# A change to a kernel

A Trainium2 kernel in Tile for eight cores. Each change is traced through the code before it is run; then its result is given, and at the end why.

## The inputs

From the reference program:

~~~python
kernel_name = 'mk_vit_tower_postln_d1_tok_img1024_r4_1adfb1'
~~~

The reference program's inputs, by name, type and shape, before any split over the cores:

~~~text
x: bfloat16 [64, 3, 96, 96]
L0_tok_ln1_g: bfloat16 [768]
L0_tok_ln1_b: bfloat16 [768]
L0_tok_W_proj: bfloat16 [768, 256]
L0_tok_b_proj: bfloat16 [256]
L0_tok_ln2_g: bfloat16 [256]
L0_tok_ln2_b: bfloat16 [256]
L0_tok_cls_token: bfloat16 [1, 1, 256]
L0_tok_pos_emb: bfloat16 [1, 37, 256]
L0_attn_Wq: bfloat16 [256, 256]
L0_attn_bq: bfloat16 [256]
L0_attn_Wk: bfloat16 [256, 256]
L0_attn_bk: bfloat16 [256]
L0_attn_Wv: bfloat16 [256, 256]
L0_attn_bv: bfloat16 [256]
L0_attn_Wo: bfloat16 [256, 256]
L0_attn_bo: bfloat16 [256]
L0_ffn_W_qkv: bfloat16 [256, 768]
L0_ffn_b_qkv: bfloat16 [768]
L0_ffn_W_gate: bfloat16 [256, 8]
L0_ffn_b_gate: bfloat16 [8]
L0_ffn_W_experts: bfloat16 [8, 256, 256]
L0_ffn_b_experts: bfloat16 [8, 256]
~~~

## The kernel

This version passes the check below.

~~~python
import numpy as np
import ml_dtypes
import concourse.bass as bass
import concourse.tile as tile
from concourse import mybir
BF = mybir.dt.bfloat16
F32 = mybir.dt.float32
ALU = mybir.AluOpType
ACT = mybir.ActivationFunctionType
AX = mybir.AxisListType
NWARM = 6
LAG = 5.0
def input_shard_spec():
    return {"x": (("core_a", "core_b", "hbm"), None, None, None)}
def _consts():
    c = np.zeros((128, 128 + 5 * 74 + 2), np.float32)
    for p in range(128):
        c[p, 498 + (p // 16) % 2] = 1.0
    c[:, :128] = np.eye(128)
    for u, base in enumerate((0, 64)):
        for j in range(37):
            c[base + j, 128 + (2 * u) * 74 + j] = 1.0
            c[base + j, 128 + (2 * u + 1) * 74 + 37 + j] = 1.0
    for j in range(74):
        c[j % 37, 128 + 4 * 74 + j] = 1.0
        c[37 + (j % 37 == 0), 128 + 4 * 74 + j] = 1.0
    return c.astype(ml_dtypes.bfloat16)
def kernel(tc, ins, outs):
    nc = tc.nc
    out = outs[0]
    V, S, P, T, Y = nc.vector, nc.scalar, nc.gpsimd, nc.tensor, nc.sync
    cst_d = nc.inline_tensor(_consts(), "cst_tab")
    from contextlib import ExitStack
    es = ExitStack()
    with es:
        W = es.enter_context(tc.sbuf_pool(name="wts", bufs=1))
        wk = es.enter_context(tc.sbuf_pool(name="work", bufs=2))
        ps = es.enter_context(tc.psum_pool(name="ps", bufs=4))
        def bank(q):
            return ps.tile([128, 512], F32, name=f"ps{q}", tag=f"ps{q}", bufs=(3, 3, 1)[q])
        X3 = W.tile([72, 2, 1536], BF, name="X3")
        Wr = W.tile([128, 2, 3, 256], BF, name="Wr")
        g1 = W.tile([128, 6], BF, name="g1")
        b1 = W.tile([128, 6], BF, name="b1")
        cst = W.tile([128, 128 + 372], BF, name="cst")
        x = ins["x"]
        ones = W.tile([128, 128], BF, name="ones")
        V.memset(ones[:], 1.0)
        warm = W.tile([128, 512], BF, name="warm")
        V.memset(warm[:], 0.0)
        wb = bank(1)
        for _ in range(NWARM):
            T.matmul(wb[:], ones[:], warm[:], start=True, stop=True)
        GB = W.tile([128, 6, 96], BF, name="GB")
        V.memset(GB[:], 0.0)
        xv = x[:, :, :, :].rearrange("(q b) c (h ph) w -> q (b c h) (ph w)", q=2, ph=16)
        Y.dma_start(out=X3[:, 0, :], in_=xv[0])
        S.dma_start(out=cst[:], in_=cst_d[:, :])
        S.dma_start(out=Wr[:].rearrange("p f c e -> p f (c e)"),
                    in_=ins["L0_tok_W_proj"][:, :].rearrange("(f p c) e -> p f (c e)", f=2, c=3))
        S.preload_act_table_set("natural_log_exp_and_others")
        Y.dma_start(out=g1[:].rearrange("p (f c) -> p f c", f=2),
                    in_=ins["L0_tok_ln1_g"][:].rearrange("(f p c) -> p f c", f=2, c=3), allow_slow_non_contiguous=True)
        Y.dma_start(out=X3[:, 1, :], in_=xv[1])
        Y.dma_start(out=b1[:].rearrange("p (f c) -> p f c", f=2),
                    in_=ins["L0_tok_ln1_b"][:].rearrange("(f p c) -> p f c", f=2, c=3), allow_slow_non_contiguous=True)
        ident = cst[:, 0:128]
        sel = [cst[:, 128 + 74 * i:128 + 74 * (i + 1)] for i in range(4)]
        araw = []
        for n in ("Wq", "Wk", "Wv", "Wo"):
            t = W.tile([128, 2, 256], BF, name="raw" + n)
            Y.dma_start(out=t[:], in_=ins["L0_attn_" + n][:, :].rearrange("(o p) i -> p o i", p=128))
            araw.append(t)
        ROWS = W.tile([128, 4, 256], BF, name="ROWS")
        V.memset(ROWS[:], 0.0)
        bprow, bqrow, bq2row, borow = [ROWS[:, i, :] for i in range(4)]
        bgrow = W.tile([128, 8], BF, name="bgrow")
        V.memset(bgrow[:], 0.0)
        BE = W.tile([128, 256], BF, name="BE")
        V.memset(BE[:], 0.0)
        GPr = W.tile([39, 512], BF, name="GPr")
        V.memset(GPr[:], 0.0)
        P.dma_start(out=bprow[0:1], in_=ins["L0_tok_b_proj"][:].unsqueeze(0))
        P.dma_start(out=GPr[37:38, 0:256], in_=ins["L0_tok_ln2_g"][:].unsqueeze(0))
        P.dma_start(out=GPr[0:37, 256:512], in_=ins["L0_tok_pos_emb"][0])
        P.dma_start(out=GPr[37:38, 256:512], in_=ins["L0_tok_ln2_b"][:].unsqueeze(0))
        P.dma_start(out=GPr[38:39, 256:512], in_=ins["L0_tok_cls_token"][0])
        Y.dma_start(out=bqrow[0:1], in_=ins["L0_attn_bq"][:].unsqueeze(0))
        Y.dma_start(out=borow[0:1], in_=ins["L0_attn_bo"][:].unsqueeze(0))
        bvc = W.tile([128, 2], BF, name="bvc")
        Y.dma_start(out=bvc[:], in_=ins["L0_attn_bv"][:].rearrange("(o p) -> p o", p=128), allow_slow_non_contiguous=True)
        Wf = W.tile([128, 2, 768], BF, name="Wf")
        Y.dma_start(out=Wf[:], in_=ins["L0_ffn_W_qkv"][:, :].rearrange("(o p) i -> p o i", p=128))
        Y.dma_start(out=bq2row[0:1], in_=ins["L0_ffn_b_qkv"][0:256].unsqueeze(0))
        Wg = W.tile([128, 2, 8], BF, name="Wg")
        Y.dma_start(out=Wg[:], in_=ins["L0_ffn_W_gate"][:, :].rearrange("(o p) i -> p o i", p=128), allow_slow_non_contiguous=True)
        Y.dma_start(out=bgrow[0:1], in_=ins["L0_ffn_b_gate"][:].unsqueeze(0))
        Y.dma_start(out=BE[0:8, :], in_=ins["L0_ffn_b_experts"][:, :])
        Y.dma_start(out=BE[8:9, :], in_=ins["L0_ffn_b_qkv"][512:768].unsqueeze(0))
        We = W.tile([128, 8, 2, 256], BF, name="We")
        for e in range(0, 8, 2):
            Y.dma_start(out=We[:, e:e + 2].rearrange("p e o f -> p (e o) f"),
                        in_=ins["L0_ffn_W_experts"][e:e + 2].rearrange("e (o p) f -> p (e o) f", p=128))
        XT = [W.tile([128, 6, 2, 74], BF, name=f"XT{q}") for q in range(2)]
        for q in range(2):
            V.memset(XT[q][:, :, :, 0:74:37], 0.0)
        eps5 = W.tile([128, 1], F32, name="eps5")
        V.memset(eps5[:], 1e-5)
        R = W.tile([96, 4, 74], BF, name="R")
        P.memset(R[64:96], 1.0)
        e32 = W.tile([96, 96], BF, name="e32")
        P.memset(e32[:], 0.0)
        P.memset(e32[0:1, 32:33], 1.0)
        e32c = W.tile([96, 1], BF, name="e32c")
        P.memset(e32c[:], 0.0)
        P.memset(e32c[32:33, :], 1.0)
        g1f = W.tile([128, 6], F32, name="g1f")
        mask = W.tile([128, 2], F32, name="mask")
        P.tensor_copy(mask[:], cst[:, 498:500])
        Wr6 = Wr[:].rearrange("p f c e -> p (f c) e")
        vps, epsvs = [None, None], [None, None]
        Wp = W.tile([128, 6, 256], BF, name="Wp")
        CB = W.tile([96, 256], BF, name="CB")
        Xw = [W.tile([72, 6, 256], BF, name=f"Xw{q}") for q in range(2)]
        SQ = [W.tile([128, 6, 148], BF, name=f"sq{q}") for q in range(2)]
        XF = [t[:].rearrange("p j u t -> p j (u t)") for t in XT]
        def x_windows(q):
            V.tensor_copy(Xw[q][:].rearrange("p w (a r) -> p w a r", a=16), X3[:, q, :].rearrange("p (a w r) -> p w a r", a=16, w=6))
        def x_transpose(q):
            tiles = []
            for f in range(2):
                t = bank(q)
                tb = t[:, 0:216].bitcast(BF)
                for w in range(6):
                    T.transpose(tb[:, w * 72:(w + 1) * 72], Xw[q][:, w, f * 128:(f + 1) * 128], ident[0:72, 0:72])
                tiles.append(tb)
            return tiles
        def x_evac(q, tiles):
            for f in range(2):
                src_ = tiles[f].rearrange("p (w b c h) -> p c b h w", w=6, b=4, c=3)
                dst_ = XT[q][:, 3 * f:3 * f + 3].rearrange("p c u (b t) -> p c (u b) t", b=2)[:, :, :, 1:37].rearrange("p c b (h w) -> p c b h w", w=6)
                (V.tensor_copy, S.copy)[f](dst_, src_)
            xa, sa = XF[q], SQ[q]
            V.tensor_tensor(sa[:, 0:3], xa[:, 0:3], xa[:, 0:3], op=ALU.mult)
            S.square(sa[:, 3:6], xa[:, 3:6])
        def x_sums(q):
            sp = bank(q)
            for k in range(2):
                for j in range(6):
                    T.matmul(sp[0:64, k * 148:(k + 1) * 148], ones[:, 0:64], (XF[q], SQ[q])[k][:, j, :],
                             start=(j == 0), stop=(j == 5))
            return sp
        def x_stats(q, sp):
            Rq = R[:, 2 * q:2 * q + 2, :].rearrange("p a b -> p (a b)")
            m2 = wk.tile([64, 148], F32, name="m2")
            S.activation(m2[:], sp[0:64, 0:148], ACT.Square, scale=1.0 / 768)
            V.tensor_scalar(Rq[0:32], sp[0:32, 0:148], 1.0 / 768, None, op0=ALU.mult)
            var = wk.tile([64, 148], F32, name="var")
            V.scalar_tensor_tensor(var[:], sp[0:64, 148:296], 1.0 / 768, m2[:], op0=ALU.mult, op1=ALU.subtract)
            lnv = wk.tile([64, 148], F32, name="lnv")
            S.activation(lnv[32:64], var[32:64], ACT.Ln, bias=eps5[32:64])
            S.activation(Rq[32:64], lnv[32:64], ACT.Exp, scale=0.5)
        def x_proj(q):
            vps[q] = [bank(q)[0:74, 0:256] for _ in range(2)]
            for pr in range(2):
                for j in range(6):
                    T.matmul(vps[q][pr], XT[q][:, j, pr, :], Wp[:, j, :], start=(j == 0), stop=False)
        def x_bias(q):
            for pr in range(2):
                T.matmul(vps[q][pr], R[:, 2 * q + pr, :], CB[:], start=False, stop=True)
            stp = bank(q)
            for u in range(2):
                T.matmul(stp[0:74, u:u + 1], R[:, 2 * q + u, :], e32c[:], start=True, stop=True)
            epsv = wk.tile([74, 2], F32, name="epsv")
            S.activation(epsv[:], stp[0:74, 0:2], ACT.Square, scale=float(np.sqrt(1e-5)))
            epsvs[q] = epsv
        WqT = W.tile([128, 2, 256], BF, name="WqT")
        WkT = W.tile([128, 2, 256], BF, name="WkT")
        WvT = W.tile([128, 2, 256], BF, name="WvT")
        WoT = W.tile([128, 2, 256], BF, name="WoT")
        GP = W.tile([74, 512], BF, name="GP")
        G2, PB = GP[:, 0:256], GP[:, 256:512]
        boB = W.tile([74, 256], BF, name="boB")
        bvb = W.tile([128, 2, 74], BF, name="bvb")
        P.tensor_copy(bvb[:], bvc[:].unsqueeze(2).broadcast_to([128, 2, 74]))
        ones2 = W.tile([128, 148], BF, name="ones2")
        P.memset(ones2[:], 1.0)
        def prep_w(wi, q):
            pt = bank(q)
            ptb = pt[:, 0:256].bitcast(BF).rearrange("p (i o) -> p i o", i=2)
            for it in range(2):
                for o in range(2):
                    T.transpose(ptb[:, it, o * 128:(o + 1) * 128], araw[wi][:, o, it * 128:(it + 1) * 128], ident)
            S.copy([WqT, WkT, WvT, WoT][wi][:], ptb)
        def prep_gp(q):
            gp = bank(q)
            T.matmul(gp[0:74, :], cst[0:39, 424:498], GPr[:], start=True, stop=True)
            S.copy(GP[:], gp[0:74, :])
        def prep_bo(q):
            pb = bank(q)
            for it in range(2):
                T.matmul(pb[0:74, 0:256], bvb[:, it, :], WoT[:, it, :], start=(it == 0), stop=False)
            T.matmul(pb[0:74, 0:256], ones[:, 0:74], borow[:], start=False, stop=True)
            S.copy(boB[:], pb[0:74, 0:256])
        ET = mybir.EngineType
        class LN:
            def __init__(self, dst, src, eps):
                self.dst, self.src, self.eps = dst, src, eps
            def stats(self):
                st = wk.tile([74, 2, 6], F32, name="st", bufs=4)
                self.mv = wk.tile([74, 2, 2], F32, name="mv", bufs=4)
                for u in range(2):
                    V.bn_stats(st[:, u], self.src[u])
                for u in range(2):
                    V.bn_aggr(self.mv[:, u], st[:, u])
            def rstd(self):
                mv = self.mv
                l = wk.tile([74, 2], F32, name="l", bufs=4)
                self.rs = rs = wk.tile([74, 2], F32, name="rs", bufs=4)
                if self.eps is None:
                    S.activation(l[:], mv[:, :, 1], ACT.Ln, bias=eps5[0:74])
                else:
                    V.tensor_tensor(l[:], mv[:, :, 1], self.eps, op=ALU.add)
                    S.activation(l[:], l[:], ACT.Ln)
                S.activation(rs[:], l[:], ACT.Exp, scale=-0.5)
            def apply(self):
                rs, mv = self.rs, self.mv
                nm = wk.tile([74, 1], F32, name="nmr", bufs=4)
                V.scalar_tensor_tensor(nm[:], mv[:, 1, 0:1], -1.0, rs[:, 1:2], op0=ALU.mult, op1=ALU.mult)
                V.tensor_scalar(self.dst[0], self.src[0], mv[:, 0, 0:1], rs[:, 0:1], op0=ALU.subtract, op1=ALU.mult)
                S.activation(self.dst[1], self.src[1], ACT.Identity, scale=rs[:, 1:2], bias=nm[:])
        def transpose_to(dst, src, q):
            t = bank(q)
            tb = t[:, 0:148].bitcast(BF).rearrange("p (u f q) -> p u f q", u=2, f=2)
            for u in range(2):
                for ft in range(2):
                    T.transpose(tb[:, u, ft, :], src[:, u, ft * 128:(ft + 1) * 128], ident[0:74, 0:74])
            S.copy(dst, tb)
        h_tm = W.tile([74, 4, 256], BF, name="h_tm")
        hres = W.tile([74, 4, 256], BF, name="hres")
        hT = W.tile([128, 4, 2, 74], BF, name="hT")
        h2 = W.tile([74, 4, 256], BF, name="h2")
        h2T = W.tile([128, 4, 2, 74], BF, name="h2T")
        fin = [W.tile([74, 256 + 8 * (i == 3)], BF, name=f"fin{i}") for i in range(4)]
        P.memset(fin[3][:, 256:264], 0.0)
        RZ = [W.tile([128, 2, 2, 16], F32, name=f"RZ{q}") for q in range(2)]
        PAD = 32
        half1 = W.tile([128, 101], BF, name="half1")
        P.memset(half1[:], 0.0)
        P.memset(half1[0:37, 0:64], 1.0)
        P.memset(half1[64:101, 64:101], 1.0)
        def order(later, earlier):
            tc.add_manual_dep(later.ins, earlier.ins.name, mybir.DependencyInfo(mybir.DependencyClass.NoSync, mybir.DependencyReason.DATA), reason="psum bank")
        class Attn:
            def __init__(self, li, xT, wq, wk_, wv, bq):
                self.li, self.xT, self.wq, self.wk, self.wv, self.bq = li, xT, wq, wk_, wv, bq
                self.V = W.tile([128, 4, 16, 17], BF, name=f"V{li}")
                P.memset(self.V[:, :, :, 16:17], 1.0)
                self.Pt = []
                for q in range(2):
                    t = W.tile([128, 1184 + PAD], BF, name=f"Pt{li}{q}")
                    P.memset(t[:, 1184:], 1.0)
                    self.Pt.append(t)
                self.QK = [W.tile([128, 6, 2, 74], BF, name=f"QK{li}{q}") for q in range(2)]
                self.A = [[W.tile([128, 256], BF, name=f"A{li}{q}{a}") for a in range(2)] for q in range(2)]
                self.sb, self.bk = [None, None], [None, None]
            def qk(self, q):
                xq, QK = self.xT[:, 2 * q:2 * q + 2], self.QK[q]
                t = bank(q)
                for ft in range(2):
                    for it in range(2):
                        T.matmul(t[:, ft * 148:(ft + 1) * 148].rearrange("p (u c) -> p u c", u=2), self.wk[:, it, ft * 128:(ft + 1) * 128],
                                 xq[:, :, it, :], start=(it == 0), stop=(it == 1))
                S.copy(QK[:, 2:6:3].rearrange("p s u c -> p s (u c)"), t[:, 0:296].rearrange("p (s c) -> p s c", s=2))
                tq = []
                for ft in range(2):
                    o_ = bank(q)[:, 0:148]
                    tq.append(o_)
                    T.matmul(o_, self.bq[:, ft * 128:(ft + 1) * 128], ones2[:], start=True, stop=False)
                    for it in range(2):
                        T.matmul(o_.rearrange("p (u c) -> p u c", u=2), self.wq[:, it, ft * 128:(ft + 1) * 128], xq[:, :, it, :], start=False, stop=(it == 1))
                for ft, par in ((0, 0), (1, 1), (1, 0), (0, 1)):
                    o_ = QK[:, 3 * ft + par].rearrange("p u c -> p (u c)")
                    if par == 0:
                        V.tensor_scalar(o_, tq[ft], mask[:, 0:1], None, op0=ALU.mult)
                    else:
                        S.mul(o_, tq[ft], mask[:, 1:2])
            def v(self, q):
                xq = self.xT[:, 2 * q:2 * q + 2]
                t = bank(2)
                for u in range(2):
                    for it in range(2):
                        T.matmul(t[0:64, u * 256:(u + 1) * 256], xq[:, u, it, 0:64], self.wv[:, it, :], start=(it == 0), stop=(it == 1))
                    for it in range(2):
                        T.matmul(t[64:101, u * 256:(u + 1) * 256], xq[:, u, it, 37:74], self.wv[:, it, :], start=(it == 0), stop=(it == 1))
                V.tensor_copy(self.V[0:101, 2 * q:2 * q + 2, :, 0:16], t[0:101].rearrange("p (u h d) -> p u h d", u=2, h=16))
            @staticmethod
            def place(i, u, ft):
                return (i, (u * 2 + ft) * 74) if i < 3 else (ft, 296 + u * 74)
            def score(self, q, i, u, ft, D):
                sb, QK, last = self.sb[q], self.QK[q], D is None
                r = slice(32 * i, 32 * i + 32)
                b_, o_ = self.place(i, u, ft)
                c = slice(o_, o_ + 74)
                d = slice((u * 2 + ft) * 74, (u * 2 + ft) * 74 + 74)
                mm = []
                mm.append(T.matmul(sb[b_][0:64, c], QK[r, 3 * ft + 2, u, 0:64],
                                   QK[r, 3 * ft:3 * ft + 2, u, 0:37], start=True, stop=last, tile_position=(32 * i, 0)))
                if not last:
                    mm.append(T.matmul(sb[b_][0:64, c], half1[:, 0:64], D[i][:, d], start=False, stop=True, tile_position=(0, 0)))
                mm.append(T.matmul(sb[b_][64:101, c], QK[r, 3 * ft + 2, u, 37:74],
                                   QK[r, 3 * ft:3 * ft + 2, u, 37:74], start=True, stop=last, tile_position=(32 * i, 64)))
                if not last:
                    mm.append(T.matmul(sb[b_][64:101, c], half1[:, 64:101], D[i][:, d], start=False, stop=True, tile_position=(0, 64)))
                return mm
            def scores(self, q, D=None):
                sb = self.sb[q] = [bank(q) for _ in range(3)]
                first = []
                for ft in range(2):
                    for u in range(2):
                        for i in range(3):
                            first += self.score(q, i, u, ft, D)
                for p_ in first[:-1]:
                    order(first[-1], p_)
                seen = wk.tile([128, 1], F32, name="seen")
                rd = V.tensor_copy(seen[64:65], sb[2][64:65, 295:296])
                for ft in range(2):
                    for u in range(2):
                        for s_ in self.score(q, 3, u, ft, D):
                            tc.add_manual_dep(s_.ins, rd.ins.name, mybir.DependencyInfo(mybir.DependencyClass.Sync, mybir.DependencyReason.DATA), reason="psum bank")
            def exps(self, q):
                for b_ in (2, 0, 1):
                    n = 444 if b_ < 2 else 296
                    S.activation(self.Pt[q][0:101, b_ * 444:b_ * 444 + n], self.sb[q][b_][0:101, 0:n], ACT.Exp, scale=0.25)
            def row_max(self, q):
                QK, D = self.QK[q], []
                idq = wk.tile([128, 37], BF, name="idq", bufs=1)
                V.tensor_tensor(idq[:], ident[:, 0:37], ident[:, 64:101], op=ALU.add)
                for i in range(4):
                    r = slice(32 * i, 32 * i + 32)
                    t = bank(q)
                    for g in range(8):
                        u, ft, par = g // 4, (g // 2) % 2, g % 2
                        T.matmul(t[0:64, g * 37:(g + 1) * 37], QK[r, 3 * ft + par, u, 0:64],
                                 QK[r, 3 * ft + 2, u, 0:37], start=True, stop=True, tile_position=(32 * i, 0))
                        T.matmul(t[64:101, g * 37:(g + 1) * 37], QK[r, 3 * ft + par, u, 37:74],
                                 QK[r, 3 * ft + 2, u, 37:74], start=True, stop=True, tile_position=(32 * i, 64))
                    mx = wk.tile([128, 8], F32, name="mx")
                    V.tensor_reduce(mx[0:101], t[0:101, 0:296].rearrange("p (g k) -> p g k", g=8), axis=AX.X, op=ALU.max)
                    V.tensor_scalar(mx[0:101], mx[0:101], -1.0, None, op0=ALU.mult)
                    d = wk.tile([128, 296], BF, name=f"D{i}", bufs=1)
                    P.memset(d[:], 0.0)
                    V.tensor_tensor(d[0:101].rearrange("p (g k) -> p g k", g=8), mx[0:101].unsqueeze(2).broadcast_to([101, 8, 37]),
                                    idq[0:101].unsqueeze(1).broadcast_to([101, 8, 37]), op=ALU.mult)
                    D.append(d)
                return D
            def pv(self, q):
                Pt = self.Pt[q]
                bk = self.bk[q] = [bank(q), bank(q)]
                for i in range(4):
                    for ft in range(2):
                        for par in range(2):
                            h = 8 * ft + 2 * i + par
                            for ab in range(2):
                                for u in range(2):
                                    kb, M = 64 * ab, (64, 37)[u]
                                    b_, o_ = self.place(i, u, ft)
                                    off = b_ * 444 + o_ + par * 37
                                    T.matmul(bk[ab][64 * u:64 * u + M, h * 17:h * 17 + 17], Pt[kb:kb + 37, off:off + M],
                                             self.V[kb:kb + 37, 2 * q + u, h, :], start=True, stop=True, tile_position=(kb, 64 * u))
            def norm(self, q):
                for ab in range(2):
                    ov = self.bk[q][ab][:, 0:272].rearrange("p (h d) -> p h d", h=16)
                    rz = RZ[q][0:101, self.li, ab]
                    V.reciprocal(rz, ov[0:101, :, 16])
                    V.tensor_tensor(self.A[q][ab][0:101, :].rearrange("p (h d) -> p h d", h=16), ov[0:101, :, 0:16],
                                    rz.unsqueeze(2).broadcast_to([101, 16, 16]), op=ALU.mult)
        at1 = Attn(0, hT, WqT, WkT, WvT, bqrow)
        at2 = Attn(1, h2T, Wf[:, :, 0:256], Wf[:, :, 256:512], Wf[:, :, 512:768], bq2row)
        Cs = [W.tile([74, 2, 128], BF, name=f"C{q}") for q in range(2)]
        for q in range(2):
            P.memset(Cs[q][:], 0.0)
            P.memset(Cs[q][:, :, 8:9], 1.0)
        class Stream:
            def __init__(self, q):
                self.q = q
                self.sl = slice(2 * q, 2 * q + 2)
                self.aT = W.tile([128, 2, 2, 74], BF, name=f"aT{q}")
                self.zn = W.tile([74, 2, 256], BF, name=f"zn{q}")
                self.xs = W.tile([128, 8, 2, 148], BF, name=f"xs{q}")
                self.Cb = W.tile([128, 9, 148], BF, name=f"Cb{q}")
            def e_stats(self):
                self.ln = LN([self.zn[:, 0], self.zn[:, 1]], vps[self.q], epsvs[self.q][:])
                self.ln.stats()
            def ln_rstd(self):
                self.ln.rstd()
            def ln_apply(self):
                self.ln.apply()
            def e_h(self):
                zn, hq = self.zn, h_tm[:, self.sl, :]
                V.tensor_tensor(zn[:], zn[:], G2.unsqueeze(1).broadcast_to([74, 2, 256]), op=ALU.mult)
                V.tensor_tensor(hq, zn[:], PB.unsqueeze(1).broadcast_to([74, 2, 256]), op=ALU.add)
            def e_res(self):
                hq = h_tm[:, self.sl, :]
                P.tensor_tensor(hres[:, self.sl, :], hq, boB[:].unsqueeze(1).broadcast_to([74, 2, 256]), op=ALU.add)
            def e_T(self):
                transpose_to(hT[:, self.sl], h_tm[:, self.sl, :], self.q)
            def sel_T(self):
                q, A = self.q, at1.A[self.q]
                t = bank(q)
                tv = t[:, 0:296].rearrange("p (u f q) -> p u f q", u=2, f=2)
                for u in range(2):
                    for ft in range(2):
                        for ab in range(2):
                            T.matmul(tv[:, u, ft, :], A[ab][0:101, ft * 128:(ft + 1) * 128], sel[2 * u + ab][0:101], start=(ab == 0), stop=(ab == 1))
                S.copy(self.aT[:], tv)
            def res(self):
                self.r_ = [bank(self.q)[0:74, 0:256] for _ in range(2)]
                for u in range(2):
                    T.matmul(self.r_[u], ident[0:74, 0:74], hres[:, 2 * self.q + u, :], start=True, stop=False)
            def wo(self):
                for u in range(2):
                    for it in range(2):
                        T.matmul(self.r_[u], self.aT[:, u, it, :], WoT[:, it, :], start=False, stop=(it == 1))
                self.ln = LN([h2[:, 2 * self.q + u, :] for u in range(2)], self.r_, None)
            def ln_stats(self):
                self.ln.stats()
            def h2_T(self):
                transpose_to(h2T[:, self.sl], h2[:, self.sl, :], self.q)
            def g_logits(self):
                q = self.q
                lg = bank(2)
                self.lv = lg[0:74, 0:16].rearrange("p (u e) -> p u e", u=2)
                for u in range(2):
                    for it in range(2):
                        T.matmul(self.lv[:, u], h2T[:, 2 * q + u, it, :], Wg[:, it, :], start=(it == 0), stop=False)
                    T.matmul(self.lv[:, u], ones[:, 0:74], bgrow[:], start=False, stop=True)
            def g_soft(self):
                lv = self.lv
                m8 = wk.tile([74, 2, 8], F32, name="m8")
                nm = wk.tile([74, 2], F32, name="nm")
                ex = wk.tile([74, 2, 8], F32, name="ex")
                sm = wk.tile([74, 2], F32, name="sm")
                em = wk.tile([74, 2, 8], F32, name="em")
                for u in range(2):
                    V.max(m8[:, u], lv[:, u])
                V.tensor_scalar(nm[:], m8[:, :, 0], -1.0, None, op0=ALU.mult)
                for u in range(2):
                    S.activation(ex[:, u], lv[:, u], ACT.Exp, bias=nm[:, u:u + 1], accum_out=sm[:, u:u + 1])
                self.m8, self.ex, self.sm, self.em = m8, ex, sm, em
            def g_comb(self):
                lv, m8, ex, sm, em = self.lv, self.m8, self.ex, self.sm, self.em
                V.reciprocal(sm[:], sm[:])
                for u in range(2):
                    V.scalar_tensor_tensor(em[:, u], lv[:, u], m8[:, u, 1:2], ex[:, u], op0=ALU.is_ge, op1=ALU.mult)
                for u in range(2):
                    V.tensor_scalar(Cs[self.q][:, u, 0:8], em[:, u], sm[:, u:u + 1], None, op0=ALU.mult)
            def g_bcast(self, half):
                C, e0, n = Cs[self.q], 4 * half, 4 + half
                cbp = bank(2)[:, 0:n * 74].bitcast(BF)
                for k in range(n):
                    for u in range(2):
                        e = e0 + k
                        w_ = C[:, u, e:e + 1].broadcast_to([74, 128]) if e < 8 else C[:, u]
                        T.transpose(cbp[:, (2 * k + u) * 74:(2 * k + u + 1) * 74], w_, ident[0:74, 0:74])
                S.copy(self.Cb[:, e0:e0 + n], cbp.rearrange("p (e c) -> p e c", c=148))
            def g_xs(self, half):
                es = slice(4 * half, 4 * half + 4)
                for ft in range(2):
                    V.tensor_tensor(self.xs[:, es, ft].rearrange("p e (u t) -> p e u t", u=2), self.Cb[:, es].rearrange("p e (u t) -> p e u t", u=2),
                                    h2T[:, self.sl, ft].unsqueeze(1).broadcast_to([128, 4, 2, 74]), op=ALU.mult)
            def check(self):
                q = self.q
                rz = RZ[q][0:101].rearrange("p l a h -> p (l a h)")
                big = wk.tile([128, 64], F32, name="big")
                bad = wk.tile([128, 64], BF, name="bad")
                P.tensor_scalar(big[0:101], rz, 1e-30, 1e30, op0=ALU.is_lt, op1=ALU.mult)
                P.tensor_tensor(bad[0:101], big[0:101], rz, op=ALU.add)
                t = bank(q)
                T.matmul(t[0:74, 0:64], ones[0:101, 0:74], bad[0:101], start=True, stop=True)
                m = wk.tile([74, 8], F32, name="m")
                V.max(m[:], t[0:74, 0:64])
                V.tensor_scalar(fin[3][:, 256 + q:257 + q], m[:, 0:1], 1e20, None, op0=ALU.is_ge)
            def again(self):
                self.safe(at1)
                self.res()
                self.sel_T()
                self.wo()
                self.ln_stats()
                self.ln_rstd()
                self.ln_apply()
                self.h2_T()
                self.safe(at2)
                self.g_logits()
                self.g_soft()
                self.g_comb()
                for u in range(2):
                    self.g_bcast(u)
                    self.g_xs(u)
                self.moe(0)
                self.moe(1)
                self.moe_sum()
                self.o_T()
                self.ln_stats()
                self.ln_rstd()
                self.ln_apply()
            def safe(self, a):
                q = self.q
                a.qk(q)
                a.v(q)
                D = a.row_max(q)
                a.scores(q, D)
                a.exps(q)
                a.pv(q)
                a.norm(q)
            def moe(self, half):
                q = self.q
                if half == 0:
                    self.fm = bank(q)
                fm = self.fm
                if half == 1:
                    for ft in range(2):
                        fs = slice(ft * 128, (ft + 1) * 128)
                        T.matmul(fm[:, ft * 148:(ft + 1) * 148], BE[:, fs], self.Cb[:, 8, :], start=False, stop=False)
                for e in range(4 * half, 4 * half + 4):
                    for it in range(2):
                        for ft in range(2):
                            fs = slice(ft * 128, (ft + 1) * 128)
                            T.matmul(fm[:, ft * 148:(ft + 1) * 148], We[:, e, it, fs], self.xs[:, e, it, :], start=(e + it + ft == 0), stop=False)
            def moe_sum(self):
                q, fm = self.q, self.fm
                self.xo = wk.tile([128, 2, 2, 74], BF, name="xo")
                for u in range(2):
                    for ft in range(2):
                        fs = slice(ft * 128, (ft + 1) * 128)
                        for ab in range(2):
                            T.matmul(fm[:, (ft * 2 + u) * 74:(ft * 2 + u + 1) * 74], at2.A[q][ab][0:101, fs], sel[2 * u + ab][0:101],
                                     start=False, stop=(u + ft + ab == 3))
                V.tensor_tensor(self.xo[:], fm[:, 0:296].rearrange("p (f u t) -> p f u t", f=2, u=2), h2T[:, self.sl].rearrange("p u f t -> p f u t"), op=ALU.add)
            def o_T(self):
                rb = [bank(self.q)[0:74, 0:128].bitcast(BF) for _ in range(2)]
                for u in range(2):
                    for ft in range(2):
                        T.transpose(rb[u][:, ft * 128:(ft + 1) * 128], self.xo[:, ft, u, :], ident)
                self.ln = LN([fin[2 * self.q + u][:, 0:256] for u in range(2)], rb, None)
        every = [W.tile([74, 8, 256 + 8 * (i == 3)], BF, name=f"every{i}") for i in range(4)]
        ov = out[:, :, :].rearrange("(r a two) t e -> a (two t) r e", r=8, two=2)
        def gather(q):
            mine = range(2 * q, 2 * q + 2)
            with tc.collective(replica_groups=[list(range(8))], shared_outs=[every[i][:] for i in mine], sems=2) as cc:
                inc = [cc.remote_dma_broadcast_einops(every[i][:], fin[i][:], remote_sem=cc.sems[i % 2], repeat="R p f -> S p R f") for i in mine]
                for i in mine:
                    cc.wait_inc(cc.sems[i % 2], inc[i % 2], acquire=[every[i][:]])
            for i in mine:
                (Y, (Y, S)[q])[i % 2].dma_start(out=ov[i], in_=every[i][:, :, 0:256])
        st = [Stream(q) for q in range(2)]
        def steps(q, t):
            s = st[q]
            L = []
            def add(dt, fn, *a):
                L.append((t + dt, q, fn, a))
            add(0.0, s.e_stats)
            add(1.0, s.ln_rstd)
            add(1.7, s.ln_apply)
            add(2.4, s.e_h)
            add(3.2, s.e_T)
            for a, b in ((at1, 4.1), (at2, 14.4)):
                add(b, a.qk, q)
                add(b + 0.7, a.v, q)
                add(b + 1.5, a.scores, q)
                add(b + 2.4, a.exps, q)
                add(b + 3.0, a.pv, q)
                add(b + 4.4, a.norm, q)
            add(5.5, s.e_res)
            add(8.4, s.res)
            add(9.5, s.sel_T)
            add(10.4, s.wo)
            add(11.2, s.ln_stats)
            add(12.2, s.ln_rstd)
            add(12.9, s.ln_apply)
            add(13.5, s.h2_T)
            add(14.5, s.g_logits)
            add(15.1, s.g_soft)
            add(15.9, s.g_comb)
            add(16.2, s.g_bcast, 0)
            add(16.3, s.g_xs, 0)
            add(16.4, s.g_bcast, 1)
            add(16.5, s.g_xs, 1)
            add(19.0, s.check)
            add(17.5, later, s.moe, 0)
            add(17.5, later, s.moe, 1)
            add(20.6, s.moe_sum)
            add(22.9, s.o_T)
            add(23.5, s.ln_stats)
            add(24.5, s.ln_rstd)
            add(25.2, s.ln_apply)
            add(25.8, gather, q)
            sl = slice(2 * q, 2 * q + 2)
            add(0.1, fill, XF[q][:, 0:3, :], 2)
            add(0.1, fill, SQ[q][:, 3:6, :], 2)
            add(0.1, fill, Wp[:, 0:2, :], 2)
            add(4.0, fill, hT[:, sl], 2)
            add(5.8, fill, at1.QK[q][:, 3:6], 2)
            add(7.0, fill, at1.Pt[q][0:101, 0:512], 2)
            add(7.0, fill, at1.Pt[q][0:101, 672:1184], 2)
            add(9.0, fill, at1.A[q][1][0:101, :], 3)
            add(10.0, fill, s.aT[:], 8)
            add(14.2, fill, h2T[:, sl], 2)
            add(16.0, fill, at2.QK[q][:, 3:6], 2)
            add(17.2, fill, at2.Pt[q][0:101, 0:512], 2)
            add(17.2, fill, at2.Pt[q][0:101, 672:1184], 2)
            if q == 0:
                add(18.9, fill, at2.A[q][1][0:101, :], 4)
            return L
        def now(fn, *a):
            fn(*a)
        def later(fn, *a):
            with tc.high_priority(-50000):
                fn(*a)
        fl = ps.tile([128, 512], F32, name="fill", tag="fill", bufs=1)
        def fill(dep, n):
            k, m = dep.shape[0], dep.shape[1]
            parts = [dep[:, j] for j in range(m)] if len(dep.shape) > 2 else [dep[:, 0:m // 2], dep[:, m // 2:m]]
            with tc.high_priority(-100000):
                for _ in range(n):
                    for p_ in parts:
                        T.matmul(fl[:, 0:p_.free_size()], ones[0:k, :], p_, start=True, stop=True)
        with tc.manual_schedule(engines={ET.PE, ET.DVE, ET.Activation}):
            x_windows(0)
            t0 = x_transpose(0)
            S.copy(g1f[:], g1[:])
            x_evac(0, t0)
            x_windows(1)
            sp0 = x_sums(0)
            t1 = x_transpose(1)
            S.mul(GB[:, :, 0:1], g1[:].unsqueeze(2), -1.0)
            S.copy(GB[:, :, 32:33], b1[:].unsqueeze(2))
            x_stats(0, sp0)
            cb = bank(1)
            T.matmul(cb[0:96, 0:256], e32[:], bprow[0:96], start=True, stop=False)
            for j in range(6):
                V.tensor_scalar(Wp[:, j, :], Wr6[:, j, :], g1f[:, j:j + 1], None, op0=ALU.mult)
                T.matmul(cb[0:96, 0:256], GB[:, j, :], Wr6[:, j, :], start=False, stop=(j == 5))
            S.copy(CB[:], cb[0:96, 0:256])
            x_proj(0)
            x_evac(1, t1)
            x_bias(0)
            prep_gp(2)
            sp1 = x_sums(1)
            x_stats(1, sp1)
            x_proj(1)
            x_bias(1)
        L = steps(0, 0.0) + steps(1, LAG)
        L += [(1.2, 0, prep_w, (0, 0)), (1.8, 0, prep_w, (1, 0)), (3.3, 0, prep_w, (2, 0)), (5.0, 0, prep_w, (3, 1)), (5.2, 0, prep_bo, (1,))]
        for _, _, fn, a in sorted(L, key=lambda x: x[0]):
            fn(*a)
        flag = W.tile([1, 1], mybir.dt.int32, name="flag")
        V.tensor_reduce(flag[:], every[3][0:1, :, 256:258], axis=AX.XY, op=ALU.max)
        fl = nc.values_load(flag[:], min_val=0, max_val=1)
        with tc.If(fl == 1, preferred_fallthrough_block=False):
            for q in range(2):
                st[q].again()
            for q in range(2):
                gather(q)
~~~

## The check

Each version is built for the chip and then run in the instruction-level simulator with its race detector on. The run must end, and the outputs must be finite and agree with the reference within bounds. A version can fail by a data race, a semaphore race, a deadlock, NaN or inf, wrong values, a read of memory that it has not written, or a refusal by the build. The simulator fills memory that was never written with NaN and refuses most reads of bytes that still belong to an earlier tile. Tile gives a tile its slot at its first write; tiles of one tag take their slots in the order in which the code first writes them, while other ready work may be reordered; a deadlock over slots is found when the kernel is built.

## Change 1, to the kernel above

~~~diff
--- before.py
+++ after.py
@@ -222,7 +222,7 @@
                 else:
                     V.tensor_tensor(l[:], mv[:, :, 1], self.eps, op=ALU.add)
                     S.activation(l[:], l[:], ACT.Ln)
-                S.activation(rs[:], l[:], ACT.Exp, scale=-0.5)
+                self.rs_op = S.activation(rs[:], l[:], ACT.Exp, scale=-0.5)
             def apply(self):
                 rs, mv = self.rs, self.mv
                 nm = wk.tile([74, 1], F32, name="nmr", bufs=4)
@@ -328,10 +328,12 @@
                     for u in range(2):
                         for s_ in self.score(q, 3, u, ft, D):
                             tc.add_manual_dep(s_.ins, rd.ins.name, mybir.DependencyInfo(mybir.DependencyClass.Sync, mybir.DependencyReason.DATA), reason="psum bank")
-            def exps(self, q):
+            def exps(self, q, after=None):
                 for b_ in (2, 0, 1):
                     n = 444 if b_ < 2 else 296
-                    S.activation(self.Pt[q][0:101, b_ * 444:b_ * 444 + n], self.sb[q][b_][0:101, 0:n], ACT.Exp, scale=0.25)
+                    ex = S.activation(self.Pt[q][0:101, b_ * 444:b_ * 444 + n], self.sb[q][b_][0:101, 0:n], ACT.Exp, scale=0.25)
+                    if after is not None and b_ != 2:
+                        order(ex, after.ln.rs_op)
             def row_max(self, q):
                 QK, D = self.QK[q], []
                 idq = wk.tile([128, 37], BF, name="idq", bufs=1)
@@ -568,8 +570,9 @@
                 add(b, a.qk, q)
                 add(b + 0.7, a.v, q)
                 add(b + 1.5, a.scores, q)
-                add(b + 2.4, a.exps, q)
-                add(b + 3.0, a.pv, q)
+                after = st[1 - q] if (a is at1) == (q == 1) else None
+                add(b + 2.4 if after is None else (12.25 + LAG, 12.25 - LAG)[q], a.exps, q, after)
+                add(b + 3.2, a.pv, q)
                 add(b + 4.4, a.norm, q)
             add(5.5, s.e_res)
             add(8.4, s.res)
~~~

### Trace

1. The diff, hunk by hunk.
 - `LN.rstd`: the Exp instruction that writes `rs` is also kept as `self.rs_op`. No buffer changes.
 - `Attn.exps`: new argument `after`. For `b_` 0 and 1 a NoSync edge through `order` puts the Exp behind `after.ln.rs_op`. Touches `Pt[q]` (written) and `sb[q]`, tags ps0/ps1 (read).
 - `steps`: picks `after`, moves `a.exps` for two of the four (layer, stream) pairs, and moves `a.pv` from b+3.0 to b+3.2. Touches the trace order, hence the order of first writes in tags ps0 and ps1, and every reader of `Pt`.

2. Which pairs move? `(a is at1) == (q == 1)`:
 - q=0, at1: True == False, so None; exps stays at 6.5.
 - q=0, at2: False == False, so `st[1]`; exps at 0 + 17.25 (was 16.8).
 - q=1, at1: True == True, so `st[0]`; exps at 5 + 7.25 = 12.25 (was 11.5).
 - q=1, at2: None; exps at 21.8.
 `st` is built before `steps` is called, so `st[1 - q]` exists. `safe` calls `a.exps(q)` with the default None.

3. Is `after.ln.rs_op` set when it is read? For q=1 at1 at 12.25, stream 0 ran `wo` at 10.4 (a new `LN`), `ln_stats` at 11.2 and `ln_rstd` at 12.2, so the attribute exists and belongs to the second LN. For q=0 at2 at 17.25, stream 1 ran `wo` at 15.4 and `ln_rstd` at 17.2. Both names are bound, with 0.05 to spare.

4. Can the new edges close a cycle? The Exp of `at1` q=1 goes behind stream 0's second rstd, which rests on at1 of stream 0 (exps at 6.5). The Exp of `at2` q=0 goes behind stream 1's second rstd, which rests on at1 of stream 1. Each edge points to an instruction traced earlier, and both ends are on ScalarE, whose queue the Trainium skill's PSUM page calls strict FIFO. No edge points forward.

5. Slots of ps0 around at2, three of them. `scores` (15.9) takes all three. Between it and 17.25 stream 0 traces only `g_comb`, `g_bcast` and `g_xs`, whose banks are tag ps2. Then `moe(0)` at 17.5 takes one, and `pv` now at 17.6 takes two; before, pv (17.4) came ahead of moe. Does the swap deadlock? moe's first matmul needs `xs` (from 16.3) and `We`, neither of which needs pv, and the Exp of `sb[2]` frees a slot. One plus two is three; `norm` at 18.8 frees two, `check` at 19.0 takes one, and `moe_sum` at 20.6 ends `fm`. That fits. For q=1 the times are 22.5 and 22.6, with the same count. The price is only that pv waits on low-priority moe.

6. ps1 around at1, q=1: `scores` at 10.6 takes three, `exps` at 12.25, `pv` at 12.3, `norm` at 13.5, `res` at 13.4. Does any `bank(1)` request fall between 10.6 and 12.25? `prep_w(3, 1)` and `prep_bo(1)` are at 5.0 and 5.2, so none does. `res` takes the third slot and waits for norm for its second; norm does not depend on res.

7. Next, everyone who reads `Pt[q]`. `pv` reads it at 12.3 and 17.6, after the moved exps. The other readers are the fills:
 `add(7.0, fill, at1.Pt[q][0:101, 0:512], 2)` and `add(17.2, fill, at2.Pt[q][0:101, 0:512], 2)`, each with a twin over `672:1184`.
 Their times:
 - at1, q=0: fill 7.0, exps 6.5. After the write.
 - at1, q=1: fill 12.0, exps 12.25. Before the write.
 - at2, q=0: fill 17.2, exps 17.25. Before the write.
 - at2, q=1: fill 22.2, exps 21.8. After the write.
 With the old times the two changed pairs were 11.5 against 12.0 and 16.8 against 17.2, so all fills followed.

8. Does anything else write those bytes earlier? `Attn.__init__` makes `Pt` in pool `W` (bufs=1), under its own name per layer and stream, and writes only `P.memset(t[:, 1184:], 1.0)`. Columns 0:1184 are written by `exps` alone; `again` comes long after. So at 12.0 `at1.Pt[1][0:101, 0:512]` has never been written. The memset gives the tile its slot, so the tile is allocated but mostly NaN.

9. Could the low priority of `fill` let it run after exps anyway? Dependencies come from the trace: the fill is traced as a reader, then exps as a writer of the same bytes, so exps must wait for the fill's matmul (WAR). `tc.high_priority(-100000)` delays the fill, and exps with it; it cannot reverse the pair. The read of unwritten bytes is therefore certain.

10. What does the read do? `T.matmul(fl[:, 0:p_.free_size()], ones[0:k, :], p_, ...)` has k=101, m=512, in two halves of 256 columns, each streaming NaN-filled SBUF as the moving operand. `fl` as a PSUM tile is never read into an output, so the output values would not show it. The fault lies in the read itself, which the check names.

11. Weighing: slots, names and edges hold (steps 3 to 6). The certain fault is the fill at 12.0 reading `at1.Pt[1]` before its only writer at 12.25; the fill at 17.2 on `at2.Pt[0]` repeats it. It should be met as a read of never-written memory, with NaN on the way as the second reading of the same event. The forecast is failure by G.

Verdict before the run: it reads memory that it has not written, or goes out of bounds (chance of passing: 4 in 100).

### Result

The version read memory that it had not written, or went out of bounds.

~~~text
concourse.bass_interp.WorkerFailure: Worker process crashed during simulation: 1 (exit code 1), 2 (exit code 1), 3 (exit code 1), 4 (exit code 1), 5 (exit code 1), 6 (exit code 1), 7 (exit code 1), 8 (exit code 1)
Worker 1 raised RuntimeError: Attempt to read data for sbuf tensor Pt01_219 (id: 62) accessed memory that's uninitialized
(The other workers' errors are in this exception's `raised`, and on stderr.)
~~~

## Trying a fix

Step 7 found this, and step 8 the missing writer. The message's Pt01_219 is layer 0, stream 1, `at1.Pt[1]`: its fills run at 12.0, its first `exps` at 12.25. Its twin, `at2.Pt[0]`, has 17.2 against 17.25. All four fills must follow their `exps`.

~~~diff
--- before.py
+++ after.py
@@ -605,12 +605,12 @@
             add(4.0, fill, hT[:, sl], 2)
             add(5.8, fill, at1.QK[q][:, 3:6], 2)
-            add(7.0, fill, at1.Pt[q][0:101, 0:512], 2)
-            add(7.0, fill, at1.Pt[q][0:101, 672:1184], 2)
+            add(7.4, fill, at1.Pt[q][0:101, 0:512], 2)
+            add(7.4, fill, at1.Pt[q][0:101, 672:1184], 2)
             add(9.0, fill, at1.A[q][1][0:101, :], 3)
             add(10.0, fill, s.aT[:], 8)
             add(14.2, fill, h2T[:, sl], 2)
             add(16.0, fill, at2.QK[q][:, 3:6], 2)
-            add(17.2, fill, at2.Pt[q][0:101, 0:512], 2)
-            add(17.2, fill, at2.Pt[q][0:101, 672:1184], 2)
+            add(17.4, fill, at2.Pt[q][0:101, 0:512], 2)
+            add(17.4, fill, at2.Pt[q][0:101, 672:1184], 2)
             if q == 0:
                 add(18.9, fill, at2.A[q][1][0:101, :], 4)
~~~

The fills land at 7.4 and 12.4 for at1, 17.4 and 22.4 for at2, behind exps at 6.5, 12.25, 17.25 and 21.8, so each read has its writer. No tile or slot is added. The remaining risk is one the crash hid: `moe` at 17.5 now takes its ps0 bank before `pv` at 17.6. One and two banks fit the three slots, and the new edges all point backward, so a pass is likely. Chance of passing: 88 in 100.

The patched version passed the check.

The run confirms the cure: with each `Pt` fill traced after its `exps`, the check passes, the at2 lines included, though no run tested the at1 or the at2 lines alone; the patched version was not run on a chip. It also bears out the slot count, with `moe` ahead of `pv` on ps0. The crash did not hide a slot deadlock, as the try says: such a deadlock is found at the build, which the failing version had already passed. The patch keeps every line of the change; it gives up only the earlier trace places of the `Pt` fills, in both streams.

## Why change 1 failed

The deciding rule, that unwritten memory may as a rule not be read, comes from the check and the message. Before the change the writers at 11.5 and 16.8 led the fills at 12.0 and 17.2, and only that lead protected these lines. The fills' order in the trace, not their priority, decides what they read.

On a chip the stale bytes would reach only the `fill` PSUM tile, which no instruction reads, so by the code only the checker objects (not run).

The trace in hindsight. The forecast of the change was right, and by the true cause. Steps 7 and 8 decided it, and the message confirms the tile.

One step is false. Step 5 says that between 15.9 and 17.25 stream 0 "traces only `g_comb`, `g_bcast` and `g_xs`"; the fills at 16.0 and 17.2 fall there too. They write the `fill` bank, so the ps0 slot count stands.

The slot doubt of steps 5 and 6 is settled: the failing program reached simulation, and the patched version, which keeps those times, ran to the end. The second pair, 17.2 against 17.25, was never seen to fail alone; the patched version does not have it.

To carry over. When a producer is moved in a time-sorted list of steps, recompute the time of every reader of its buffer for each stream, including dummy reads that only keep an engine busy.
